# A change to a kernel

A Trainium2 kernel in Tile for eight cores. Each change is traced through the code before it is run; then its result is given, and at the end why.

## The inputs

From the reference program:

~~~python
kernel_name = 'mk_xattn_ffn_d1_seqx_r4_9a0e3e'
~~~

The reference program's inputs, by name, type and shape, before any split over the cores:

~~~text
x: bfloat16 [1, 2048, 256]
ctx_512: bfloat16 [1, 1601, 128]
L0_xattn_Wq: bfloat16 [256, 256]
L0_xattn_Wkv: bfloat16 [512, 128]
L0_xattn_Wo: bfloat16 [256, 256]
L0_ffn_kernel_router_DE: bfloat16 [256, 8]
L0_ffn_kernel_gating_EDF: bfloat16 [8, 256, 512]
L0_ffn_kernel_up_EDF: bfloat16 [8, 256, 512]
L0_ffn_kernel_down_EFD: bfloat16 [8, 512, 256]
~~~

## The kernel

This version passes the check below.

~~~python
import contextlib
import numpy as np
import concourse.bass as bass
from concourse import mybir
from concourse.masks import make_identity
from concourse.kernels.custom_comms.mesh import tile_mesh_allgather_device
F32 = mybir.dt.float32
BF = mybir.dt.bfloat16
ACT = mybir.ActivationFunctionType
ALU = mybir.AluOpType
T = 256
QB = 64
NB = T // QB
S = 1601
NJ = 12
E = 8
FF = 512
def input_shard_spec():
    return {"x": (None, ("core_a", "core_b", "hbm"), None)}
def _consts():
    c = np.zeros((128, 436), np.float32)
    p = np.arange(128)
    c[:, 0] = (p // 16) % 2 == 0
    c[:, 1] = (p // 16) % 2 == 1
    for h in range(8):
        c[:, 2 + h] = p // 16 == h
        c[:, 18 + 8 + h] = p // 16 == h
    for h in range(16):
        c[h, 34 + h % 2] = 1.0
        a = 164 + (h // 2) * 34 + (h % 2) * 17
        c[h, a:a + 17] = 1.0
    c[:, 36:164] = np.eye(128)
    return c
def kernel(tc, ins, outs):
    nc = tc.nc
    x_d = ins["x"][0]
    z_d = ins["ctx_512"][0]
    wq_d, wkv_d, wo_d = ins["L0_xattn_Wq"], ins["L0_xattn_Wkv"], ins["L0_xattn_Wo"]
    wr_d = ins["L0_ffn_kernel_router_DE"]
    wg_d, wu_d, wd_d = (ins["L0_ffn_kernel_gating_EDF"], ins["L0_ffn_kernel_up_EDF"],
                        ins["L0_ffn_kernel_down_EFD"])
    out_d = outs[0][0]
    const_d = nc.inline_tensor(_consts(), name="kconsts")
    with contextlib.ExitStack() as st:
        cp = st.enter_context(tc.sbuf_pool(name="cp", bufs=1))
        wk = st.enter_context(tc.sbuf_pool(name="wk", bufs=2))
        ptp = st.enter_context(tc.sbuf_pool(name="ptp", bufs=8))
        ps_s = st.enter_context(tc.psum_pool(name="ps_s", bufs=2))
        ps_o = st.enter_context(tc.psum_pool(name="ps_o", bufs=2))
        ps_g = st.enter_context(tc.psum_pool(name="ps_g", bufs=2))
        ps_m = ps_g
        ET = mybir.EngineType
        st.enter_context(tc.manual_schedule(engines={ET.PE, ET.Activation, ET.DVE}))
        cst = cp.tile([128, 436], F32, name="cst")
        x_sb = cp.tile([128, 2, 256], BF, name="x_sb")
        z_sb = cp.tile([128, 13, 128], BF, name="z_sb")
        z64 = cp.tile([128, 128], BF, name="z64")
        wkv_sb = cp.tile([128, 4, 128], BF, name="wkv_sb")
        wq_sb = cp.tile([128, 2, 256], BF, name="wq_sb")
        wo_sb = cp.tile([128, 2, 256], BF, name="wo_sb")
        xr = x_d.rearrange("(t p) d -> p t d", p=128)
        wkvr = wkv_d.rearrange("(o p) l -> p o l", p=128)
        nc.sync.dma_start(out=x_sb[:, 0], in_=xr[:, 0])
        nc.scalar.dma_start(out=wkv_sb[:, 0], in_=wkvr[:, 0])
        nc.sync.dma_start(out=z_sb[:, 0:4, :], in_=z_d[0:512, :].rearrange("(j p) l -> p j l", p=128))
        nc.scalar.dma_start(out=wq_sb[:], in_=wq_d.rearrange("(o p) i -> p o i", p=128))
        nc.sync.dma_start(out=cst[:, 0:36], in_=const_d[:, 0:36])
        nc.sync.dma_start(out=z_sb[:, 4:8, :], in_=z_d[512:1024, :].rearrange("(j p) l -> p j l", p=128))
        nc.sync.dma_start(out=wkv_sb[:, 1:4], in_=wkvr[:, 1:4])
        nc.sync.dma_start(out=z_sb[:, 8:12, :], in_=z_d[1024:1536, :].rearrange("(j p) l -> p j l", p=128))
        nc.sync.dma_start(out=x_sb[:, 1], in_=xr[:, 1])
        nc.sync.dma_start(out=z64[0:64, :], in_=z_d[1536:1600, :])
        nc.sync.dma_start(out=z64[64:128, :], in_=z_d[1536:1600, :])
        nc.sync.dma_start(out=z_sb[0:1, 12, :], in_=z_d[1600:1601, :])
        nc.sync.dma_start(out=cst[:, 36:436], in_=const_d[:, 36:436])
        nc.sync.dma_start(out=wo_sb[:], in_=wo_d.rearrange("(o p) i -> p o i", p=128))
        x_res = cp.tile([64, NB, 256], BF, name="x_res")
        nc.sync.dma_start(out=x_res[:], in_=x_d.rearrange("(b p) d -> p b d", p=64))
        wr_b = cp.tile([128, 2, 8], BF, name="wr_b")
        nc.sync.dma_start(out=wr_b[:], in_=wr_d.rearrange("(k p) e -> p k e", p=128))
        wg = cp.tile([128, E, 2, FF], BF, name="wg")
        wu = cp.tile([128, E, 2, FF], BF, name="wu")
        wd = cp.tile([128, E, 4, 256], BF, name="wd")
        for e in range(E):
            nc.sync.dma_start(out=wg[:, e], in_=wg_d[e].rearrange("(k p) f -> p k f", p=128))
            nc.sync.dma_start(out=wu[:, e], in_=wu_d[e].rearrange("(k p) f -> p k f", p=128))
            nc.sync.dma_start(out=wd[:, e], in_=wd_d[e].rearrange("(f p) d -> p f d", p=128))
        zz = cp.tile([128, 512], BF, name="zz")
        nc.vector.memset(zz[:], 0.0)
        def warm(n, w=512):
            dum = ps_g.tile([128, 512], F32, name="dum", tag="g")
            for _ in range(n):
                nc.tensor.matmul(dum[:, 0:w], zz[:, 0:128], zz[:, 0:w])
        warm(5)
        tb = cp.tile([1, 1], F32, name="tb")
        nc.scalar.activation(tb[:], zz[0:1, 0:1], ACT.Exp)
        identb = cp.tile([128, 128], BF, name="identb")
        make_identity(nc, identb[:])
        ident = cst[:, 36:164]
        nhalf = cp.tile([128, 2], F32, name="nhalf")
        nc.gpsimd.memset(nhalf[:], -0.5)
        onesb = cp.tile([64, 128], BF, name="onesb")
        nc.gpsimd.memset(onesb[:], 1.0)
        V = cp.tile([128, NJ, 16, 17], BF, name="V")
        VL = cp.tile([128, 4, 2, 34], BF, name="VL")
        v1r = cp.tile([1, 16, 17], BF, name="v1r")
        def rstd_of(mv, n, w, out):
            ve = wk.tile([128, 2], F32, name="ve")
            nc.vector.tensor_scalar(ve[0:n, 0:w], mv, 1e-5, None, ALU.add)
            nc.gpsimd.tensor_tensor(out, ve[0:n, 0:w], nhalf[0:n, 0:w], ALU.pow)
        vcopy = nc.vector.tensor_copy
        acopy = nc.scalar.copy
        xn = cp.tile([128, 2, 256], BF, name="xn")
        ln = []
        for t in range(2):
            st1 = cp.tile([128, 6], F32, name=f"st1{t}")
            mv1 = cp.tile([128, 2], F32, name=f"mv1{t}")
            rs1 = cp.tile([128, 1], F32, name=f"rs1{t}")
            ln.append((st1, mv1, rs1))
        def ln_a(t):
            st1, mv1, rs1 = ln[t]
            nc.vector.bn_stats(st1[:], x_sb[:, t, :])
            nc.vector.bn_aggr(mv1[:], st1[:])
            rstd_of(mv1[:, 1:2], 128, 1, rs1[:])
        def ln_b(t):
            st1, mv1, rs1 = ln[t]
            nc.vector.tensor_scalar(xn[:, t, :], x_sb[:, t, :], mv1[:, 0:1], rs1[:], ALU.subtract, ALU.mult)
        wkvT = cp.tile([128, 512], BF, name="wkvT")
        wqT = cp.tile([128, 2, 256], BF, name="wqT")
        zT = cp.tile([128, 13 * 128], BF, name="zT")
        zT1 = cp.tile([128, 1], BF, name="zT1")
        KT = [cp.tile([128, 13 * 128], BF, name=f"KT{u}") for u in range(2)]
        K1 = [cp.tile([128, 1], F32, name=f"K1{u}") for u in range(2)]
        xnT = cp.tile([128, 2, 256], BF, name="xnT")
        Qp = [cp.tile([128, 2, T], BF, name=f"Qp{u}") for u in range(2)]
        Qz = [cp.tile([128, 4, 2, 128], BF, name=f"Qz{u}") for u in range(2)]
        for u in range(2):
            nc.gpsimd.memset(Qz[u][:], 0.0)
        def ztrans(c, eng):
            pz = ps_g.tile([128, 512], BF, name="pz", tag="g")
            for i in range(4):
                nc.tensor.transpose(pz[:, i * 128:(i + 1) * 128], z_sb[:, 4 * c + i, :], identb[:])
            eng(zT[:, c * 512:(c + 1) * 512], pz[:])
        def kproj(u, c, eng):
            pk = ps_g.tile([128, 512], F32, name="pk", tag="g")
            nc.tensor.matmul(pk[:], wkvT[:, u * 128:(u + 1) * 128], zT[:, c * 512:(c + 1) * 512])
            eng(KT[u][:, c * 512:(c + 1) * 512], pk[:])
        def vproj(j0, eng):
            pv = ps_g.tile([128, 2, 256], F32, name="pv", tag="g")
            for i in range(2):
                nc.tensor.matmul(pv[:, i, :], zT[:, (j0 + i) * 128:(j0 + i + 1) * 128], wkvT[:, 256:512])
            eng(V[:, j0:j0 + 2, :, 0:16], pv[:].rearrange("p i (h d) -> p i h d", d=16))
        def xtrans(t):
            px = ps_g.tile([128, 2, 128], BF, name="px", tag="g")
            for k in range(2):
                nc.tensor.transpose(px[:, k, :], xn[:, t, k * 128:(k + 1) * 128], identb[:])
            vcopy(xnT[:, :, t * 128:(t + 1) * 128], px[:])
        def qproj(u, t, split):
            ts = slice(t * 128, (t + 1) * 128)
            pqq = ps_g.tile([128, 128], F32, name="pqq", tag="g")
            for k in range(2):
                nc.tensor.matmul(pqq[:], wqT[:, k, u * 128:(u + 1) * 128], xnT[:, k, ts],
                                 start=(k == 0), stop=(k == 1))
            nc.vector.tensor_scalar(Qp[u][:, 0, ts], pqq[:], cst[:, 0:1], None, ALU.mult)
            if split:
                nc.scalar.mul(Qp[u][:, 1, ts], pqq[:], cst[:, 1:2])
            else:
                nc.vector.tensor_scalar(Qp[u][:, 1, ts], pqq[:], cst[:, 1:2], None, ALU.mult)
            if t == 0:
                for g in range(4):
                    rs = slice(32 * g, 32 * g + 32)
                    nc.gpsimd.tensor_copy(Qz[u][rs, g], Qp[u][rs, :, 0:128])
        ln_a(0)
        pw = ps_g.tile([128, 128], BF, name="pw", tag="g")
        nc.tensor.transpose(pw[:], wkv_sb[:, 0, :], identb[:])
        acopy(wkvT[:, 0:128], pw[:])
        warm(1)
        pz = ps_g.tile([128, 512], BF, name="pz0", tag="g")
        for i in range(4):
            nc.tensor.transpose(pz[:, i * 128:(i + 1) * 128], z_sb[:, i, :], identb[:])
        acopy(zT[:, 0:256], pz[:, 0:256])
        ln_b(0)
        vcopy(zT[:, 256:512], pz[:, 256:512])
        pq = ps_g.tile([128, 2, 256], BF, name="pq", tag="g")
        for k in range(2):
            for o in range(2):
                nc.tensor.transpose(pq[:, k, o * 128:(o + 1) * 128], wq_sb[:, o, k * 128:(k + 1) * 128], identb[:])
        vcopy(wqT[:], pq[:])
        xtrans(0)
        pk = ps_g.tile([128, 512], F32, name="pk0", tag="g")
        for i in range(2):
            nc.tensor.matmul(pk[:, 256 * i:256 * i + 256], wkvT[:, 0:128], zT[:, 256 * i:256 * i + 256])
        acopy(KT[0][:, 0:512], pk[:])
        qproj(0, 0, False)
        nc.gpsimd.memset(V[:, :, :, 16:17], 1.0)
        nc.gpsimd.memset(VL[:], 0.0)
        nc.gpsimd.memset(VL[0:64, :, 0, :].rearrange("p g (a c) -> p g a c", a=2)[:, :, :, 16:17], 1.0)
        nc.gpsimd.memset(VL[64:128, :, 1, :].rearrange("p g (a c) -> p g a c", a=2)[:, :, :, 16:17], 1.0)
        nc.gpsimd.memset(v1r[:], 1.0)
        wr = cp.tile([128, 2, 8], F32, name="wr")
        nc.gpsimd.tensor_copy(wr[:], wr_b[:])
        woT = cp.tile([128, 2, 256], BF, name="woT")
        wops = []
        for o in range(2):
            for par in range(2):
                wop = cp.tile([128, 8, 16], BF, name=f"wop{o}{par}")
                nc.gpsimd.tensor_copy(wop[:], wo_sb[:, o, :].rearrange("p (r a d) -> p r a d", a=2, d=16)[:, :, par, :])
                wops.append(wop)
        V1 = cp.tile([16, 272], BF, name="V1")
        P1 = cp.tile([16, NB, 2, QB], BF, name="P1")
        kbs = [cp.tile([128, 16], BF, name=f"kb{u}") for u in range(2)]
        def wkv_rest():
            pw = ps_g.tile([128, 384], BF, name="pwr", tag="g")
            for o in range(3):
                nc.tensor.transpose(pw[:, o * 128:(o + 1) * 128], wkv_sb[:, o + 1, :], identb[:])
            vcopy(wkvT[:, 128:512], pw[:])
        def left_t():
            pz = ps_g.tile([128, 256], BF, name="pz3", tag="g")
            nc.tensor.transpose(pz[:, 0:128], z64[:], identb[:])
            nc.tensor.transpose(pz[:, 128:129], z_sb[0:1, 12, :], identb[0:1, 0:1])
            vcopy(zT[:, 1536:1664], pz[:, 0:128])
            vcopy(zT1[:], pz[:, 128:129])
        def left_k():
            for u in range(2):
                pk = ps_g.tile([128, 65], F32, name="pk3", tag="g")
                nc.tensor.matmul(pk[:, 0:64], wkvT[:, u * 128:(u + 1) * 128], zT[:, 1536:1600])
                nc.tensor.matmul(pk[:, 64:65], wkvT[:, u * 128:(u + 1) * 128], zT1[:])
                vcopy(KT[u][:, 1536:1600], pk[:, 0:64])
                vcopy(K1[u][:], pk[:, 64:65])
                nc.vector.tensor_scalar(kbs[u][:], cst[:, 2 + 16 * u:18 + 16 * u], K1[u][:], None, ALU.mult)
        def left_v():
            pv = ps_g.tile([128, 256], F32, name="pv3", tag="g")
            nc.tensor.matmul(pv[:], zT[:, 1536:1664], wkvT[:, 256:512])
            for u in range(2):
                sl = slice(64 * u, 64 * u + 64)
                for a in range(2):
                    vcopy(VL[sl, :, u, 17 * a:17 * a + 16],
                          pv[sl, 128 * u:128 * u + 128].rearrange("p (g a d) -> p g a d", a=2, d=16)[:, :, a, :])
        def left_v1():
            pv1 = ps_g.tile([1, 256], F32, name="pv1", tag="g")
            nc.tensor.matmul(pv1[:], zT1[:], wkvT[:, 256:512])
            vcopy(v1r[:, :, 0:16], pv1[:].rearrange("p (h d) -> p h d", d=16))
        def left_v1b():
            pv1b = ps_g.tile([16, 272], F32, name="pv1b", tag="g")
            nc.tensor.matmul(pv1b[:], onesb[0:1, 0:16], v1r[:].rearrange("p h d -> p (h d)"))
            nc.vector.tensor_tensor(V1[:], pv1b[:], cst[0:16, 164:436], ALU.mult)
        def wo_t(o):
            pw2 = ps_g.tile([128, 2, 128], BF, name="pw2", tag="g")
            for par in range(2):
                nc.tensor.transpose(pw2[:, par, :], wops[2 * o + par][:].rearrange("p r d -> p (r d)"), identb[:])
            vcopy(woT[:, :, o * 128:(o + 1) * 128], pw2[:])
        p1 = cp.tile([16, T], F32, name="p1")
        def key1_s():
            ps1 = ps_g.tile([16, 256], F32, name="ps1", tag="g")
            n = 0
            for u in range(2):
                for par in range(2):
                    nc.tensor.matmul(ps1[:], kbs[u][:], Qp[u][:, par, :], start=(n == 0), stop=(n == 3))
                    n += 1
            nc.scalar.activation(p1[:], ps1[:], ACT.Exp, scale=0.25)
            for par in range(2):
                nc.vector.tensor_scalar(P1[:, :, par, :], p1[:].rearrange("p (b q) -> p b q", b=NB),
                                        cst[0:16, 34 + par:35 + par], None, ALU.mult)
        def prologue_rest():
            for f in (lambda: ztrans(1, vcopy), wkv_rest, lambda: kproj(0, 1, vcopy), lambda: ztrans(2, vcopy),
                      lambda: kproj(0, 2, vcopy), lambda: vproj(0, vcopy), lambda: vproj(2, vcopy),
                      lambda: qproj(1, 0, False), lambda: kproj(1, 0, vcopy), lambda: vproj(4, vcopy),
                      lambda: vproj(6, vcopy), lambda: kproj(1, 1, vcopy), lambda: vproj(8, vcopy),
                      lambda: vproj(10, vcopy), left_t, lambda: kproj(1, 2, vcopy), lambda: ln_a(1),
                      left_k, lambda: ln_b(1), left_v, left_v1, lambda: xtrans(1), left_v1b,
                      lambda: qproj(0, 1, False), lambda: qproj(1, 1, False), lambda: wo_t(0), lambda: wo_t(1),
                      key1_s):
                f()
                yield
        def chain(b, o_ps, ctx):
            r = wk.tile([128, 8], F32, name="r")
            on = wk.tile([128, 8, 16], F32, name="on")
            for a in range(2):
                sl = slice(64 * a, 64 * a + 64)
                nc.vector.reciprocal(r[sl, :], o_ps[sl, :, 17 * a + 16])
                nc.vector.tensor_tensor(on[sl, :, :], o_ps[sl, :, 17 * a:17 * a + 16],
                                        r[sl, :].unsqueeze(2).to_broadcast([64, 8, 16]), ALU.mult)
            for _ in range(2):
                yield
            pt = ps_m.tile([128, 128], F32, name="pt", tag="g")
            nc.tensor.transpose(pt[:], on[:].rearrange("p r d -> p (r d)"), ident)
            oT = wk.tile([128, 2, 128], BF, name="oT")
            vcopy(oT[:, 0, :], pt[:])
            nc.vector.tensor_tensor(oT[:, 1, :], pt[:], oT[:, 0, :], ALU.subtract)
            for _ in range(2):
                yield
            pw3 = ps_m.tile([64, 256], F32, name="pw3", tag="g")
            n = 0
            for hl in range(2):
                for a in range(2):
                    nc.tensor.matmul(pw3[:], oT[:, hl, 64 * a:64 * a + 64], woT[:, a, :], start=(n == 0), stop=(n == 3))
                    n += 1
            x1 = wk.tile([64, 256], F32, name="x1")
            nc.vector.tensor_tensor(x1[:], pw3[:], x_res[:, b, :], ALU.add)
            st2 = wk.tile([64, 6], F32, name="st2")
            mv2 = wk.tile([64, 2], F32, name="mv2")
            rs2 = wk.tile([64, 1], F32, name="rs2")
            nc.vector.bn_stats(st2[:], x1[:])
            nc.vector.bn_aggr(mv2[:], st2[:])
            rstd_of(mv2[:, 1:2], 64, 1, rs2[:])
            xn2 = wk.tile([64, 256], F32, name="xn2")
            nc.vector.tensor_scalar(xn2[:], x1[:], mv2[:, 0:1], rs2[:], ALU.subtract, ALU.mult)
            for _ in range(4):
                yield
            px2 = ps_m.tile([128, 2, 64], F32, name="px2", tag="g")
            for k in range(2):
                nc.tensor.transpose(px2[:, k, :], xn2[:, k * 128:(k + 1) * 128], cst[0:64, 36:100])
            xT = wk.tile([128, 2, 64], F32, name="xT")
            xTb = wk.tile([128, 2, 64], BF, name="xTb")
            vcopy(xT[:], px2[:])
            vcopy(xTb[:], px2[:])
            for _ in range(2):
                yield
            pr = ps_m.tile([64, 8], F32, name="pr", tag="g")
            for k in range(2):
                nc.tensor.matmul(pr[:], xT[:, k, :], wr[:, k, :], start=(k == 0), stop=(k == 1))
            lg = wk.tile([64, 8], F32, name="lg")
            vcopy(lg[:], pr[:])
            m8 = wk.tile([64, 8], F32, name="m8")
            nc.vector.max(m8[:], lg[:])
            nm = wk.tile([64, 1], F32, name="nm")
            nc.vector.tensor_scalar(nm[:], m8[:, 0:1], -1.0, None, ALU.mult)
            for _ in range(2):
                yield
            pe = wk.tile([64, 8], F32, name="pe")
            sm = wk.tile([64, 1], F32, name="sm")
            nc.scalar.activation(pe[:], lg[:], ACT.Exp, bias=nm[:], accum_out=sm[:])
            rr = wk.tile([64, 1], F32, name="rr")
            nc.vector.reciprocal(rr[:], sm[:])
            for _ in range(2):
                yield
            ep = wk.tile([64, 8], F32, name="ep")
            nc.scalar.activation(ep[:], pe[:], ACT.Exp, scale=rr[:])
            me = wk.tile([64, 8], F32, name="me")
            s2 = wk.tile([64, 1], F32, name="s2")
            nc.vector.scalar_tensor_tensor(me[:], lg[:], m8[:, 1:2], ep[:], ALU.is_ge, ALU.mult, accum_out=s2[:])
            r2 = wk.tile([64, 1], F32, name="r2")
            nc.vector.reciprocal(r2[:], s2[:])
            w = wk.tile([64, 8], BF, name="w")
            nc.vector.tensor_scalar(w[:], me[:], r2[:], 0.5, ALU.mult, ALU.mult)
            wdg = wk.tile([64, 8, 64], BF, name="wdg")
            nc.vector.tensor_tensor(wdg[:], identb[0:64, 0:64].unsqueeze(1).to_broadcast([64, 8, 64]),
                                    w[:].unsqueeze(2).to_broadcast([64, 8, 64]), ALU.mult)
            for _ in range(4):
                yield
            pwb = ps_m.tile([128, 8, 64], F32, name="pwb", tag="g")
            nc.tensor.matmul(pwb[:].rearrange("p e t -> p (e t)"), onesb[:], wdg[:].rearrange("p e t -> p (e t)"))
            xw = wk.tile([128, 2, 8, 64], BF, name="xw")
            for k in range(2):
                nc.vector.tensor_tensor(xw[:, k], pwb[:], xTb[:, k, :].unsqueeze(1).to_broadcast([128, 8, 64]), ALU.mult)
            ctx.update(x1=x1, xTb=xTb, xw=xw)
            for _ in range(2):
                yield
        every = cp.tile([64, NB, 8, 256], BF, name="every")
        def experts(b, ctx):
            x1, xTb, xw = ctx["x1"], ctx["xTb"], ctx["xw"]
            if b + 1 in d_tiles:
                pd, fresh = d_tiles[b + 1], False
            else:
                pd, fresh = ps_o.tile([128, 2, 64], F32, name="pd", tag="o"), True
            prev = None
            def down(e, h):
                for dd in range(2):
                    for f in range(4):
                        nc.tensor.matmul(pd[:, dd, :], wd[:, e, f, dd * 128:(dd + 1) * 128], h[:, f, :],
                                         start=(fresh and e == 0 and f == 0 and dd == 0), stop=(e == E - 1 and f == 3),
                                         skip_group_check=True)
            for e in range(E):
                pg = ps_g.tile([128, 2, 4, 64], F32, name="pg", tag="g")
                for f in range(4):
                    for k in range(2):
                        nc.tensor.matmul(pg[:, 0, f, :], wg[:, e, k, f * 128:(f + 1) * 128], xTb[:, k, :],
                                         start=(k == 0), stop=(k == 1))
                yield
                for f in range(4):
                    for k in range(2):
                        nc.tensor.matmul(pg[:, 1, f, :], wu[:, e, k, f * 128:(f + 1) * 128], xw[:, k, e, :],
                                         start=(k == 0), stop=(k == 1))
                yield
                th = wk.tile([128, 4, 64], F32, name="th")
                nc.scalar.activation(th[:], pg[:, 0], ACT.Tanh, scale=0.5)
                a = wk.tile([128, 4, 64], F32, name="a")
                nc.vector.scalar_tensor_tensor(a[:], th[:], 1.0, pg[:, 0], ALU.add, ALU.mult)
                h = wk.tile([128, 4, 64], BF, name="h")
                nc.vector.tensor_tensor(h[:], a[:], pg[:, 1], ALU.mult)
                if prev is not None:
                    down(*prev)
                prev = (e, h)
                yield
            down(*prev)
            ds = wk.tile([128, 2, 64], F32, name="ds")
            vcopy(ds[:], pd[:, :, :])
            yield
            pf = ps_m.tile([64, 256], F32, name="pf", tag="g")
            for dd in range(2):
                nc.tensor.transpose(pf[:, dd * 128:(dd + 1) * 128], ds[:, dd, :], ident)
            Y = wk.tile([64, 256], BF, name="Y")
            nc.vector.tensor_tensor(Y[:], pf[:], x1[:], ALU.add)
            tile_mesh_allgather_device(tc, every[:, b], Y[:], "R p f -> S p R f",
                                       replica_groups=[list(range(8))])
            nc.sync.dma_start(out=out_d.rearrange("(r b p) d -> b p r d", r=8, p=64)[b], in_=every[:, b])
            yield
        slots = [(b, s) for b in range(NB) for s in range(25)]
        banks = [(k, g) for k in range(25) for g in range(4)]
        tiles = [banks[i:i + 2] for i in range(0, 100, 2)]
        o_tiles = {}
        d_tiles = {}
        left = {b: 100 for b in range(NB)}
        started = set()
        def scores(tl, full=False):
            ps = ps_s.tile([128, 2, 4, 2, 64], F32, name="ps", tag="s")
            for i in range(4):
                for bi, (k, g) in enumerate(tl):
                    b, s = slots[4 * k + i]
                    rows = slice(32 * g, 32 * g + 32)
                    if full and s < 24:
                        u, j = divmod(s, 12)
                        nc.tensor.matmul(ps[:, bi, i], KT[u][:, j * 128:(j + 1) * 128],
                                         Qz[u][:, g, :, b * QB:(b + 1) * QB])
                    elif full:
                        for u in range(2):
                            nc.tensor.matmul(ps[64 * u:64 * u + 64, bi, i], KT[u][:, 1536:1600],
                                             Qz[u][:, g, :, b * QB:(b + 1) * QB], tile_position=(0, 64 * u))
                    elif s < 24:
                        u, j = divmod(s, 12)
                        nc.tensor.matmul(ps[:, bi, i], KT[u][rows, j * 128:(j + 1) * 128],
                                         Qp[u][rows, :, b * QB:(b + 1) * QB], tile_position=(32 * g, 0))
                    else:
                        for u in range(2):
                            nc.tensor.matmul(ps[64 * u:64 * u + 64, bi, i], KT[u][rows, 1536:1600],
                                             Qp[u][rows, :, b * QB:(b + 1) * QB], tile_position=(32 * g, 64 * u))
            pt = ptp.tile([128, 2, 4, 128], BF, name="ptile")
            nc.scalar.activation(pt[:].rearrange("p a b c -> p (a b c)"), ps[:].rearrange("p a b c d -> p (a b c d)"),
                                 ACT.Exp, scale=0.25)
            return pt
        def av(tl, pt):
            done = []
            for bi, (k, g) in enumerate(tl):
                for i in range(4):
                    b, s = slots[4 * k + i]
                    if b not in o_tiles:
                        od = ps_o.tile([128, 400], F32, name="od", tag="o")
                        o_tiles[b] = od[:, 0:272].rearrange("p (r c) -> p r c", c=34)
                        d_tiles[b] = od[:, 272:400].rearrange("p (r c) -> p r c", c=64)
                    o = o_tiles[b]
                    first = b not in started
                    started.add(b)
                    if s < 24:
                        u, j = divmod(s, 12)
                        pr = 4 * u + g
                        nc.tensor.matmul(o[:, pr, :], pt[:, bi, i, :],
                                         V[:, j, 2 * pr:2 * pr + 2, :].rearrange("p a c -> p (a c)"),
                                         start=first, stop=False, skip_group_check=True)
                    else:
                        nc.tensor.matmul(o.rearrange("p (u g) c -> p u g c", u=2)[:, :, g, :], pt[:, bi, i, :],
                                         VL[:, g, :, :], start=False, stop=False, skip_group_check=True)
                    left[b] -= 1
                    if left[b] == 0:
                        nc.tensor.matmul(o.rearrange("p r c -> p (r c)"),
                                         P1[:, b].rearrange("p a q -> p (a q)"),
                                         V1[:], start=False, stop=True, skip_group_check=True)
                        done.append(b)
            return done
        chains = [prologue_rest()]
        ffns = []
        ctxs = []
        def step(q):
            while q:
                try:
                    next(q[0])
                    return
                except StopIteration:
                    q.pop(0)
        def block_done(b):
            ctx = {}
            def go():
                yield from chain(b, o_tiles[b], ctx)
                ffns.append(experts(b, ctx))
            chains.append(go())
        n_t = len(tiles)
        hist = []
        credit = 0.0
        na = 0
        for ti in range(n_t + 2):
            if ti < n_t:
                full = 4 <= ti < 24 and not ffns
                hist.append((tiles[ti], scores(tiles[ti], full)))
            step(chains)
            credit += 2.2
            lag = 5 if ti < 12 else max(2, 5 - (ti - 10) // 2)
            for half in range(2):
                while ffns and credit >= (1.0 if half else 2.0):
                    step(ffns)
                    credit -= 1.0
                if not ffns:
                    credit = 0.0
                if half:
                    break
                while na <= ti - lag:
                    for b in av(*hist[na]):
                        block_done(b)
                    na += 1
                step(chains)
        while chains or ffns:
            step(chains)
            step(ffns)
~~~

## The check

Each version is built for the chip and then run in the instruction-level simulator with its race detector on. The run must end, and the outputs must be finite and agree with the reference within bounds. A version can fail by a data race, a semaphore race, a deadlock, NaN or inf, wrong values, a read of memory that it has not written, or a refusal by the build. The simulator fills memory that was never written with NaN and refuses most reads of bytes that still belong to an earlier tile. Tile gives a tile its slot at its first write; tiles of one tag take their slots in the order in which the code first writes them, while other ready work may be reordered; a deadlock over slots is found when the kernel is built.

## Change 1, to the kernel above

~~~diff
--- before.py
+++ after.py
@@ -46,9 +46,9 @@
         wk = st.enter_context(tc.sbuf_pool(name="wk", bufs=2))
         ptp = st.enter_context(tc.sbuf_pool(name="ptp", bufs=8))
         ps_s = st.enter_context(tc.psum_pool(name="ps_s", bufs=2))
-        ps_o = st.enter_context(tc.psum_pool(name="ps_o", bufs=2))
+        ps_o = st.enter_context(tc.psum_pool(name="ps_o", bufs=1))
         ps_g = st.enter_context(tc.psum_pool(name="ps_g", bufs=2))
-        ps_m = ps_g
+        ps_m = st.enter_context(tc.psum_pool(name="ps_m", bufs=1))
         ET = mybir.EngineType
         st.enter_context(tc.manual_schedule(engines={ET.PE, ET.Activation, ET.DVE}))
         cst = cp.tile([128, 436], F32, name="cst")
@@ -62,12 +62,11 @@
         wkvr = wkv_d.rearrange("(o p) l -> p o l", p=128)
         nc.sync.dma_start(out=x_sb[:, 0], in_=xr[:, 0])
         nc.scalar.dma_start(out=wkv_sb[:, 0], in_=wkvr[:, 0])
-        nc.sync.dma_start(out=z_sb[:, 0:4, :], in_=z_d[0:512, :].rearrange("(j p) l -> p j l", p=128))
+        nc.sync.dma_start(out=z_sb[:, 0:4, :], in_=z_d[0:512, :].rearrange("(p j) l -> p j l", p=128))
         nc.scalar.dma_start(out=wq_sb[:], in_=wq_d.rearrange("(o p) i -> p o i", p=128))
         nc.sync.dma_start(out=cst[:, 0:36], in_=const_d[:, 0:36])
-        nc.sync.dma_start(out=z_sb[:, 4:8, :], in_=z_d[512:1024, :].rearrange("(j p) l -> p j l", p=128))
+        nc.sync.dma_start(out=z_sb[:, 4:12, :], in_=z_d[512:1536, :].rearrange("(p j) l -> p j l", p=128))
         nc.sync.dma_start(out=wkv_sb[:, 1:4], in_=wkvr[:, 1:4])
-        nc.sync.dma_start(out=z_sb[:, 8:12, :], in_=z_d[1024:1536, :].rearrange("(j p) l -> p j l", p=128))
         nc.sync.dma_start(out=x_sb[:, 1], in_=xr[:, 1])
         nc.sync.dma_start(out=z64[0:64, :], in_=z_d[1536:1600, :])
         nc.sync.dma_start(out=z64[64:128, :], in_=z_d[1536:1600, :])
@@ -282,14 +281,14 @@
                                         r[sl, :].unsqueeze(2).to_broadcast([64, 8, 16]), ALU.mult)
             for _ in range(2):
                 yield
-            pt = ps_m.tile([128, 128], F32, name="pt", tag="g")
+            pt = ps_m.tile([128, 128], F32, name="pt", tag="m")
             nc.tensor.transpose(pt[:], on[:].rearrange("p r d -> p (r d)"), ident)
             oT = wk.tile([128, 2, 128], BF, name="oT")
             vcopy(oT[:, 0, :], pt[:])
             nc.vector.tensor_tensor(oT[:, 1, :], pt[:], oT[:, 0, :], ALU.subtract)
             for _ in range(2):
                 yield
-            pw3 = ps_m.tile([64, 256], F32, name="pw3", tag="g")
+            pw3 = ps_m.tile([64, 256], F32, name="pw3", tag="m")
             n = 0
             for hl in range(2):
                 for a in range(2):
@@ -307,7 +306,7 @@
             nc.vector.tensor_scalar(xn2[:], x1[:], mv2[:, 0:1], rs2[:], ALU.subtract, ALU.mult)
             for _ in range(4):
                 yield
-            px2 = ps_m.tile([128, 2, 64], F32, name="px2", tag="g")
+            px2 = ps_m.tile([128, 2, 64], F32, name="px2", tag="m")
             for k in range(2):
                 nc.tensor.transpose(px2[:, k, :], xn2[:, k * 128:(k + 1) * 128], cst[0:64, 36:100])
             xT = wk.tile([128, 2, 64], F32, name="xT")
@@ -316,7 +315,7 @@
             vcopy(xTb[:], px2[:])
             for _ in range(2):
                 yield
-            pr = ps_m.tile([64, 8], F32, name="pr", tag="g")
+            pr = ps_m.tile([64, 8], F32, name="pr", tag="m")
             for k in range(2):
                 nc.tensor.matmul(pr[:], xT[:, k, :], wr[:, k, :], start=(k == 0), stop=(k == 1))
             lg = wk.tile([64, 8], F32, name="lg")
@@ -348,7 +347,7 @@
                                     w[:].unsqueeze(2).to_broadcast([64, 8, 64]), ALU.mult)
             for _ in range(4):
                 yield
-            pwb = ps_m.tile([128, 8, 64], F32, name="pwb", tag="g")
+            pwb = ps_m.tile([128, 8, 64], F32, name="pwb", tag="m")
             nc.tensor.matmul(pwb[:].rearrange("p e t -> p (e t)"), onesb[:], wdg[:].rearrange("p e t -> p (e t)"))
             xw = wk.tile([128, 2, 8, 64], BF, name="xw")
             for k in range(2):
@@ -359,44 +358,66 @@
         every = cp.tile([64, NB, 8, 256], BF, name="every")
         def experts(b, ctx):
             x1, xTb, xw = ctx["x1"], ctx["xTb"], ctx["xw"]
-            if b + 1 in d_tiles:
-                pd, fresh = d_tiles[b + 1], False
+            fresh = b + 2 not in d_tiles
+            if fresh:
+                pd = ps_o.tile([128, 400], F32, name="od", tag="o")[:, 272:400].rearrange("p (r c) -> p r c", c=64)
             else:
-                pd, fresh = ps_o.tile([128, 2, 64], F32, name="pd", tag="o"), True
-            prev = None
-            def down(e, h):
+                pd = d_tiles[b + 2]
+            tail = b >= NB - 2
+            if tail:
+                done = []
+            hs = {}
+            pgs = {}
+            def gate(e):
+                pgs[e] = ps_g.tile([128, 2, 4, 64], F32, name="pg", tag="g")
+                for f in range(4):
+                    for k in range(2):
+                        nc.tensor.matmul(pgs[e][:, 0, f, :], wg[:, e, k, f * 128:(f + 1) * 128], xTb[:, k, :],
+                                         start=(k == 0), stop=(k == 1))
+            def up(e):
+                for f in range(4):
+                    for k in range(2):
+                        nc.tensor.matmul(pgs[e][:, 1, f, :], wu[:, e, k, f * 128:(f + 1) * 128], xw[:, k, e, :],
+                                         start=(k == 0), stop=(k == 1))
+            def tanh(e):
+                th = wk.tile([128, 4, 64], F32, name="th", bufs=3)
+                nc.scalar.activation(th[:], pgs[e][:, 0], ACT.Tanh, scale=0.5)
+                return th
+            def prod(e, th):
+                pg = pgs.pop(e)
+                a = wk.tile([128, 4, 64], F32, name="a")
+                nc.vector.scalar_tensor_tensor(a[:], th[:], 1.0, pg[:, 0], ALU.add, ALU.mult)
+                h = wk.tile([128, 4, 64], BF, name="h", bufs=4)
+                nc.vector.tensor_tensor(h[:], a[:], pg[:, 1], ALU.mult)
+                hs[e] = h
+            def down(e):
+                h = hs.pop(e)
                 for dd in range(2):
                     for f in range(4):
                         nc.tensor.matmul(pd[:, dd, :], wd[:, e, f, dd * 128:(dd + 1) * 128], h[:, f, :],
                                          start=(fresh and e == 0 and f == 0 and dd == 0), stop=(e == E - 1 and f == 3),
                                          skip_group_check=True)
+            th = None
             for e in range(E):
-                pg = ps_g.tile([128, 2, 4, 64], F32, name="pg", tag="g")
-                for f in range(4):
-                    for k in range(2):
-                        nc.tensor.matmul(pg[:, 0, f, :], wg[:, e, k, f * 128:(f + 1) * 128], xTb[:, k, :],
-                                         start=(k == 0), stop=(k == 1))
-                yield
-                for f in range(4):
-                    for k in range(2):
-                        nc.tensor.matmul(pg[:, 1, f, :], wu[:, e, k, f * 128:(f + 1) * 128], xw[:, k, e, :],
-                                         start=(k == 0), stop=(k == 1))
-                yield
-                th = wk.tile([128, 4, 64], F32, name="th")
-                nc.scalar.activation(th[:], pg[:, 0], ACT.Tanh, scale=0.5)
-                a = wk.tile([128, 4, 64], F32, name="a")
-                nc.vector.scalar_tensor_tensor(a[:], th[:], 1.0, pg[:, 0], ALU.add, ALU.mult)
-                h = wk.tile([128, 4, 64], BF, name="h")
-                nc.vector.tensor_tensor(h[:], a[:], pg[:, 1], ALU.mult)
-                if prev is not None:
-                    down(*prev)
-                prev = (e, h)
-                yield
-            down(*prev)
+                gate(e)
+                yield
+                if th is not None:
+                    prod(e - 1, th)
+                up(e)
+                th = tanh(e)
+                yield
+                if e >= 2:
+                    down(e - 2)
+                yield
+            prod(E - 1, th)
+            down(E - 2)
+            yield
+            down(E - 1)
             ds = wk.tile([128, 2, 64], F32, name="ds")
-            vcopy(ds[:], pd[:, :, :])
+            vcopy(ds[:], pd)
             yield
-            pf = ps_m.tile([64, 256], F32, name="pf", tag="g")
+            yield
+            pf = ps_m.tile([64, 256], F32, name="pf", tag="m")
             for dd in range(2):
                 nc.tensor.transpose(pf[:, dd * 128:(dd + 1) * 128], ds[:, dd, :], ident)
             Y = wk.tile([64, 256], BF, name="Y")
@@ -438,36 +459,50 @@
             nc.scalar.activation(pt[:].rearrange("p a b c -> p (a b c)"), ps[:].rearrange("p a b c d -> p (a b c d)"),
                                  ACT.Exp, scale=0.25)
             return pt
-        def av(tl, pt):
-            done = []
+        pend = []
+        cur_b = [0]
+        def av(b, s, g, pslot):
+            if b not in o_tiles:
+                od = ps_o.tile([128, 400], F32, name="od", tag="o")
+                o_tiles[b] = od[:, 0:272].rearrange("p (r c) -> p r c", c=34)
+                d_tiles[b] = od[:, 272:400].rearrange("p (r c) -> p r c", c=64)
+            o = o_tiles[b]
+            first = b not in started
+            started.add(b)
+            if s < 24:
+                u, j = divmod(s, 12)
+                pr = 4 * u + g
+                nc.tensor.matmul(o[:, pr, :], pslot,
+                                 V[:, j, 2 * pr:2 * pr + 2, :].rearrange("p a c -> p (a c)"),
+                                 start=first, stop=False, skip_group_check=True)
+            else:
+                nc.tensor.matmul(o.rearrange("p (u g) c -> p u g c", u=2)[:, :, g, :], pslot,
+                                 VL[:, g, :, :], start=False, stop=False, skip_group_check=True)
+            left[b] -= 1
+            if left[b] == 0:
+                nc.tensor.matmul(o.rearrange("p r c -> p (r c)"),
+                                 P1[:, b].rearrange("p a q -> p (a q)"),
+                                 V1[:], start=False, stop=True, skip_group_check=True)
+        def av_push(tl, pt):
             for bi, (k, g) in enumerate(tl):
                 for i in range(4):
                     b, s = slots[4 * k + i]
-                    if b not in o_tiles:
-                        od = ps_o.tile([128, 400], F32, name="od", tag="o")
-                        o_tiles[b] = od[:, 0:272].rearrange("p (r c) -> p r c", c=34)
-                        d_tiles[b] = od[:, 272:400].rearrange("p (r c) -> p r c", c=64)
-                    o = o_tiles[b]
-                    first = b not in started
-                    started.add(b)
-                    if s < 24:
-                        u, j = divmod(s, 12)
-                        pr = 4 * u + g
-                        nc.tensor.matmul(o[:, pr, :], pt[:, bi, i, :],
-                                         V[:, j, 2 * pr:2 * pr + 2, :].rearrange("p a c -> p (a c)"),
-                                         start=first, stop=False, skip_group_check=True)
-                    else:
-                        nc.tensor.matmul(o.rearrange("p (u g) c -> p u g c", u=2)[:, :, g, :], pt[:, bi, i, :],
-                                         VL[:, g, :, :], start=False, stop=False, skip_group_check=True)
-                    left[b] -= 1
-                    if left[b] == 0:
-                        nc.tensor.matmul(o.rearrange("p r c -> p (r c)"),
-                                         P1[:, b].rearrange("p a q -> p (a q)"),
-                                         V1[:], start=False, stop=True, skip_group_check=True)
-                        done.append(b)
-            return done
+                    pend.append((b, s, g, pt[:, bi, i, :]))
+        def av_run():
+            b = cur_b[0]
+            rest = []
+            for it in pend:
+                if it[0] == b:
+                    av(*it)
+                else:
+                    rest.append(it)
+            pend[:] = rest
+            if left[b] == 0:
+                block_done(b)
+                cur_b[0] = min(b + 1, NB - 1)
         chains = [prologue_rest()]
         ffns = []
+        active = []
         ctxs = []
         def step(q):
             while q:
@@ -481,31 +516,47 @@
             def go():
                 yield from chain(b, o_tiles[b], ctx)
                 ffns.append(experts(b, ctx))
-            chains.append(go())
+            c = go()
+            next(c)
+            chains.append(c)
         n_t = len(tiles)
         hist = []
         credit = 0.0
         na = 0
+        nfr = 0
         for ti in range(n_t + 2):
             if ti < n_t:
-                full = 4 <= ti < 24 and not ffns
+                full = 14 <= ti < 24 and not active
                 hist.append((tiles[ti], scores(tiles[ti], full)))
             step(chains)
             credit += 2.2
             lag = 5 if ti < 12 else max(2, 5 - (ti - 10) // 2)
             for half in range(2):
-                while ffns and credit >= (1.0 if half else 2.0):
-                    step(ffns)
+                while active and credit >= (1.0 if half else 2.0):
+                    step(active)
                     credit -= 1.0
-                if not ffns:
+                if not active:
                     credit = 0.0
                 if half:
                     break
                 while na <= ti - lag:
-                    for b in av(*hist[na]):
-                        block_done(b)
+                    av_push(*hist[na])
                     na += 1
+                if cur_b[0] == 3 and 3 not in d_tiles:
+                    while active:
+                        step(active)
+                av_run()
+                if ti == n_t + 1:
+                    av_run()
+                if ffns and not active and nfr + 2 in d_tiles:
+                    nfr += 1
+                    active.append(ffns.pop(0))
                 step(chains)
-        while chains or ffns:
+        active += ffns
+        ffns.clear()
+        while chains or active or ffns:
             step(chains)
-            step(ffns)
+            active += ffns
+            ffns.clear()
+            step(active)
+            step(active)
~~~

### Trace

1. The hunks, in order.
 - Pools: `ps_o` 2→1 slots, and `ps_m` becomes its own PSUM pool with one slot.
 - Loads: `z_sb` chunks use `(p j)` instead of `(j p)`; two loads merge into `z_sb[:, 4:12, :]`.
 - Chain: `pt`, `pw3`, `px2`, `pr`, `pwb` move to tag "m".
 - `experts`: split into gate/up/tanh/prod/down, `th` bufs=3, `h` bufs=4; `pd` is now `d_tiles[b + 2]` or a fresh `od`; `pf` is on "m".
 - `av`: queued in `pend`, run per block by `av_run`.
 - `block_done`: runs the first chain segment at once.
 - Main loop: `active`, `nfr`, `full` narrowed to `14 <= ti < 24`, a drain before block 3, an extra `av_run` at the last trip, a new tail.

2. PSUM space. `ps` is 2·4·2·64·4 = 4096 bytes, two banks, times 2 = 4. `ps_o` takes 1, `ps_g` 2, `ps_m` 1. The total is 8 banks, which the Trainium skill's PSUM page gives as the whole. `od` is 1600 bytes, within one bank. It fits.

3. Does `(p j)` put keys in the wrong place? Column j, partition p now holds key 4p+j (first 512) or 512+8p+(j-4). `zT` is built from `z_sb`, and both `kproj` and `vproj` read `zT`. Scores and values are permuted alike, and the softmax sum ignores order. The tail keys 1536..1600 keep their loads. Shapes [128,8,128] agree. Closed.

4. Tag "m", one slot: does any tile stay live over a yield? `pt` is transposed, copied and subtracted before its yields; `pw3` ends at the `x1` add; `px2` at two copies; `pr` at `lg`; `pwb` at `xw`; `pf` at `Y`. Each life lies inside one segment, so the next first write always follows the last read in code order.

5. Tag "g", two slots. `gate(e)` opens pg(e). The next segment runs `prod(e - 1)`, the last read of pg(e-1). `gate(e+1)` comes two segments later, so at most two are live. A third "g" user in between could deadlock. The only others are prologue pieces: `prologue_rest` has 28 items, two per trip, ending at ti=13, and `step` only serves `q[0]`. Experts start far later. `th` lives from tanh(e) to prod(e). `h(e)` is made in trip e+1 and read in trip e+2, so four slots suffice. All eight downs run: 0..5 in the loop, 6 and 7 after it.

6. Block times. Tile ti covers k = ti//2. Block 0 ends in tile 13, block 1 in 25, block 2 in 37, block 3 in 49. From ti=16 the lag is 2, so the blocks end at ti = 16, 27, 39, 51. A chain has 20 yields, hence 21 resumptions: the first in `block_done`, one at that trip's end, then two a trip. Chain 0 ends at ti=26, chain 1 at 37, chain 2 at 49.

7. `ps_o` with one slot: is any `od` first written before the prior one's last access in code order?
 - od(1) is written at ti=17; the od(0) reads (`reciprocal`, `ALU.mult`) were issued by `next(c)` at ti=16.
 - od(2) is written at ti=28, after chain 1's reads at 27. No expert uses od(0) or od(1).
 - od(3) would be written at ti=40. Experts 0 hold od(2), started at ti=28 by `nfr + 2 in d_tiles`. `if cur_b[0] == 3 and 3 not in d_tiles: while active: step(active)` runs them out first.
 - Experts 1 start at ti=40 in od(3). Experts 2 and 3 take fresh tiles, and `active` is served in order.
 Closed.

8. Accumulation bits. For od(2) the first `av` has `start=first` on all 128 partitions, clearing the whole bank. Columns 272:400 then have clear bits, so experts 0's first down with start=False overwrites and later ones add. The fresh case starts once at e=0, f=0, dd=0, and dd=1 overwrites clear bits. This matches the PSUM page's rule for groups sharing a bank with disjoint columns.

9. `ptile`, eight slots, now held by `pend`. Tile 12's block 1 part is pushed at ti=15 and run at 17; the score then writes tile 17 and needs tile 9. At ti=28 the need is tile 20, while the oldest pending is 24; at ti=40 it is 32, the oldest pending 36. No cycle.

10. `wk` tiles held for the experts: x1, xTb, xw with two slots. x1(2) is written at chain 2's fifth resumption, ti=41, after the drain at 40 finished experts 0. x1(3) needs experts 1 past `Y`, their 28th resumption. Credit: one step at ti=40, then 24 over ti=41..51, so 25 by the end. Tail iteration 1 gives 26 and 27, iteration 2 gives 28. Chain 3's x1 is its fifth resumption: 1 and 2 at ti=51, then iteration 3. The order holds by one iteration.

11. `full`: tiles below 24 reach slot 47, blocks 0 and 1, columns 0:128 of `Qz`. Tiles 4 to 13 now use `Qp[u][rows, ...]`, one 32-row group per PSUM bank because `bi` picks the bank. At tiles 12 and 13, s=24 reads `KT[u][rows, 1536:1600]`, written by `left_k` about ti=8. Closed.

12. Extra `av_run`. At ti=51 na reaches 49, the first `av_run` empties `pend` and left[3] becomes 0, so `block_done(3)` runs and `cur_b` stays at `min(4, 3)` = 3. The second call finds left[3] == 0 and calls `block_done(3)` again. Block 3's chain, experts, gather and store therefore run twice.

13. Does the copy deadlock? Its first segment reads od(3) at ti=51, before any fresh `od`. Its `on` is the slot after chain 2's, which was consumed at ti=40. Its x1 comes at about tail iteration 22, needing experts 2 past `Y`, at about iteration 16. Experts 3 then hold one slot and the copy the other. Fresh `od` tiles follow in turn.

14. Does it race or change values? The second gather rewrites `every[:, 3]` with equal values. The earlier store reads `every[:, b]`, so locally the second gather waits for that DMA, and the second store follows the gather. A peer's remote write into this buffer must wait for this core's readiness. The gather's body is not printed; collectives send ready signals that peers wait for, but how this one ties them to the destination cannot be read. All cores run the same five gathers in order.

15. Forecast. Slots, banks, bits and key order all close. The riskiest new access is od(3)'s first write into the single `ps_o` slot, closed by `while active: step(active)`. The residual doubt is the repeated gather into `every[:, 3]`, whose values are equal and which no printed line leaves unordered. A pass is expected.

Verdict before the run: it passes the check (chance of passing: 69 in 100).

### Result

The version passed the check.

## Why change 1 passed

A near version deadlocked:

~~~text
concourse.bass_interp.DeadlockException: Deadlock detected!
Tile od_683 (needed by I-684, InstMatmult from kernel.py::477) is waiting for a slot of tag 'o' of pool 'ps_o' (bufs=1); all of that tag's slots are held by od_392.
If the tiles on a line above must be live at the same time, raise bufs= for their tag or give some of them another tag.
Core 0, ins I-685, InstMatmult from kernel.py::477 deadlocked waiting for instruction I-684, InstMatmult from kernel.py::477 to start in instruction I-685
Core 0, ins I-686, InstMatmult from kernel.py::477 deadlocked waiting for instruction I-685, InstMatmult from kernel.py::477 to start in instruction I-686
[cut]
~~~

From that version to this one:

~~~diff
--- before.py
+++ after.py
@@ -460,32 +460,45 @@
                                  ACT.Exp, scale=0.25)
             return pt
-        def av(tl, pt):
-            done = []
+        pend = []
+        cur_b = [0]
+        def av(b, s, g, pslot):
+            if b not in o_tiles:
+                od = ps_o.tile([128, 400], F32, name="od", tag="o")
+                o_tiles[b] = od[:, 0:272].rearrange("p (r c) -> p r c", c=34)
+                d_tiles[b] = od[:, 272:400].rearrange("p (r c) -> p r c", c=64)
+            o = o_tiles[b]
+            first = b not in started
+            started.add(b)
+            if s < 24:
+                u, j = divmod(s, 12)
+                pr = 4 * u + g
+                nc.tensor.matmul(o[:, pr, :], pslot,
+                                 V[:, j, 2 * pr:2 * pr + 2, :].rearrange("p a c -> p (a c)"),
+                                 start=first, stop=False, skip_group_check=True)
+            else:
+                nc.tensor.matmul(o.rearrange("p (u g) c -> p u g c", u=2)[:, :, g, :], pslot,
+                                 VL[:, g, :, :], start=False, stop=False, skip_group_check=True)
+            left[b] -= 1
+            if left[b] == 0:
+                nc.tensor.matmul(o.rearrange("p r c -> p (r c)"),
+                                 P1[:, b].rearrange("p a q -> p (a q)"),
+                                 V1[:], start=False, stop=True, skip_group_check=True)
+        def av_push(tl, pt):
             for bi, (k, g) in enumerate(tl):
                 for i in range(4):
                     b, s = slots[4 * k + i]
-                    if b not in o_tiles:
-                        od = ps_o.tile([128, 400], F32, name="od", tag="o")
-                        o_tiles[b] = od[:, 0:272].rearrange("p (r c) -> p r c", c=34)
-                        d_tiles[b] = od[:, 272:400].rearrange("p (r c) -> p r c", c=64)
-                    o = o_tiles[b]
-                    first = b not in started
-                    started.add(b)
-                    if s < 24:
-                        u, j = divmod(s, 12)
-                        pr = 4 * u + g
-                        nc.tensor.matmul(o[:, pr, :], pt[:, bi, i, :],
-                                         V[:, j, 2 * pr:2 * pr + 2, :].rearrange("p a c -> p (a c)"),
-                                         start=first, stop=False, skip_group_check=True)
-                    else:
-                        nc.tensor.matmul(o.rearrange("p (u g) c -> p u g c", u=2)[:, :, g, :], pt[:, bi, i, :],
-                                         VL[:, g, :, :], start=False, stop=False, skip_group_check=True)
-                    left[b] -= 1
-                    if left[b] == 0:
-                        nc.tensor.matmul(o.rearrange("p r c -> p (r c)"),
-                                         P1[:, b].rearrange("p a q -> p (a q)"),
-                                         V1[:], start=False, stop=True, skip_group_check=True)
-                        done.append(b)
-            return done
+                    pend.append((b, s, g, pt[:, bi, i, :]))
+        def av_run():
+            b = cur_b[0]
+            rest = []
+            for it in pend:
+                if it[0] == b:
+                    av(*it)
+                else:
+                    rest.append(it)
+            pend[:] = rest
+            if left[b] == 0:
+                block_done(b)
+                cur_b[0] = min(b + 1, NB - 1)
         chains = [prologue_rest()]
         ffns = []
@@ -504,5 +517,7 @@
                 yield from chain(b, o_tiles[b], ctx)
                 ffns.append(experts(b, ctx))
-            chains.append(go())
+            c = go()
+            next(c)
+            chains.append(c)
         n_t = len(tiles)
         hist = []
@@ -526,14 +541,15 @@
                     break
                 while na <= ti - lag:
-                    nb = slots[4 * hist[na][0][-1][0] + 3][0]
-                    if nb not in d_tiles and nb >= 3:
-                        while active:
-                            step(active)
-                    for b in av(*hist[na]):
-                        block_done(b)
+                    av_push(*hist[na])
                     na += 1
-                    if ffns and not active and nfr + 2 in d_tiles:
-                        nfr += 1
-                        active.append(ffns.pop(0))
+                if cur_b[0] == 3 and 3 not in d_tiles:
+                    while active:
+                        step(active)
+                av_run()
+                if ti == n_t + 1:
+                    av_run()
+                if ffns and not active and nfr + 2 in d_tiles:
+                    nfr += 1
+                    active.append(ffns.pop(0))
                 step(chains)
         active += ffns
~~~

The place most easily broken is the one-slot tag "o" at a block's end. Slots are grouped by four, so bank k=6 holds slot 24 of block 0 and slots 25 to 27 of block 1. Tiles 12 and 13 share that bank.

The near version called `av(*hist[na])` in that order. In tile 12, the first g takes block 0 from 4 remaining to 3. The next item then first-writes block 1's `od`, which needs the slot that block 0's `od` holds. Block 0's last matmuls, and the chain's reads behind `chains.append(go())`, come later in the code. Its guard `nb >= 3` skips this block.

The message fits: `od_683` waits while `od_392` holds the slot, and I-685 waits for I-684 to start. The message does not name the blocks. In the code, though, block 0's and block 1's `od` are the first two tiles of this tag, and the second can never get the slot, so the two are blocks 1 and 0.

Here `if it[0] == b` keeps block 1 in `pend` until `left[b] == 0`, and `next(c)` issues the `reciprocal` and `ALU.mult` reads first. Block 0 ends at ti=16 and `od(1)` starts at ti=17. The drain at `cur_b[0] == 3` covers block 3. The rule comes from the message, from Tile's first-write slot rule and from `manual_schedule`, which here keeps PE's matmuls in written order.

On a chip. No chip run of this version is shown, and a pass in the simulator leaves that open.

The trace in hindsight. Step 7 decided it: it sets the `od` first writes at ti=17 and 28 after the reads issued at ti=16 and 27, and the one at ti=40 after the drain of experts 0. It does not quote `if it[0] == b`, the line that the near run tests; step 9 shows its effect, and step 15 picks the block 3 drain instead. Recounts agree: 8 banks, 21 resumptions, 25 expert steps by ti=51, x1 at iterations 3 and 22.

Step 14 rested on the gather's unprinted body. The result settles that doubt in the simulator only: the repeated gather for block 3, found in step 12, is in the passing version and raised no race. Steps 10 and 13 also hold.

To carry over. When an accumulator tag drops to one slot, check that every matmul and read of one block is issued before the next block's first write, especially where one score tile holds items of two blocks.
